# A change to a kernel

A Trainium2 kernel in raw Bass for eight cores. Each change is traced through the code before it is run; then its result is given, and at the end why.

## The reference

~~~python
import numpy as np
import jax
import jax.numpy as jnp
def _softmax(x, axis=-1):
    return jax.nn.softmax(x, axis=axis)
def _gelu(x):
    return jax.nn.gelu(x, approximate=True)
def _silu(x):
    return jax.nn.silu(x)
def _sigmoid(x):
    return jax.nn.sigmoid(x)
def _layernorm(x, axis=-1, eps=1e-5):
    m = jnp.mean(x, axis=axis, keepdims=True)
    v = jnp.var(x, axis=axis, keepdims=True)
    return (x - m) / jnp.sqrt(v + eps)
def _scatter_add(tgt, idx, src, axis=0):
    return tgt.at[idx].add(src)
def _segment_sum(src, seg, n):
    return jax.ops.segment_sum(src, seg, n)
kernel_name = 'mk_seq_preln_d1_jaxref_2048_9ac964'
def setup_inputs(seed: int = 0):
    np.random.seed(seed)
    _w = jnp.asarray
    def _L0_attn_setup():
        import jax, jax.numpy as jnp
        import numpy as np
        D_MODEL = 2048
        N_HEADS = 16
        N_KV_HEADS = 4
        HEAD_DIM = D_MODEL // N_HEADS
        ROPE_BASE = 10000.0
        def _rope_tables(T, head_dim):
            half = head_dim // 2
            theta = 1.0 / ROPE_BASE ** (jnp.arange(half, dtype=jnp.float32) / half)
            m = jnp.arange(T, dtype=jnp.float32)
            freqs = jnp.outer(m, theta)
            return (jnp.cos(freqs), jnp.sin(freqs))
        def _apply_rope(x, cos, sin):
            half = x.shape[-1] // 2
            x1, x2 = (x[..., :half], x[..., half:])
            cos = cos[None, None, :, :]
            sin = sin[None, None, :, :]
            return jnp.concatenate([x1 * cos - x2 * sin, x1 * sin + x2 * cos], axis=-1)
        key = jax.random.key(seed)
        ks = jax.random.split(key, 5)
        B, T = (4, 2048)
        x = jax.random.normal(ks[0], (B, T, D_MODEL), dtype=jnp.float32)
        Wq = jax.random.normal(ks[1], (D_MODEL, N_HEADS * HEAD_DIM), dtype=jnp.float32) * 0.02
        Wk = jax.random.normal(ks[2], (D_MODEL, N_KV_HEADS * HEAD_DIM), dtype=jnp.float32) * 0.02
        Wv = jax.random.normal(ks[3], (D_MODEL, N_KV_HEADS * HEAD_DIM), dtype=jnp.float32) * 0.02
        Wo = jax.random.normal(ks[4], (N_HEADS * HEAD_DIM, D_MODEL), dtype=jnp.float32) * (0.02 / np.sqrt(2.0))
        return {'x': x, 'Wq': Wq, 'Wk': Wk, 'Wv': Wv, 'Wo': Wo}
    _L0_attn_in = _L0_attn_setup()
    def _L0_ffn_setup():
        import jax, jax.numpy as jnp
        import numpy as np
        TOP_K = 8
        NEG_INF = -1000000000.0
        key = jax.random.key(seed)
        ks = jax.random.split(key, 6)
        B, S, H, I, E, G, GS = (1, 2048, 2048, 1408, 64, 8, 8)
        sc = 0.02
        return {'hidden_states': jax.random.normal(ks[0], (B, S, H), jnp.float32), 'gate_w': jax.random.normal(ks[1], (E, H), jnp.float32) * sc, 'mask_up_w': jax.random.normal(ks[2], (G, H, GS), jnp.float32) * sc, 'gate_proj_w': jax.random.normal(ks[3], (G, I, H), jnp.float32) * sc, 'up_proj_w': jax.random.normal(ks[4], (G, I, H), jnp.float32) * sc, 'down_proj_w': jax.random.normal(ks[5], (G, H, I), jnp.float32) * sc, 'inv_map': jnp.arange(G * GS, dtype=jnp.int64).reshape(G, GS)}
    _L0_ffn_in = _L0_ffn_setup()
    _d = {
        "L0_attn_x": _L0_attn_in["x"],
        "L0_attn_Wq": _L0_attn_in["Wq"],
        "L0_attn_Wk": _L0_attn_in["Wk"],
        "L0_attn_Wv": _L0_attn_in["Wv"],
        "L0_attn_Wo": _L0_attn_in["Wo"],
        "L0_ffn_gate_w": _L0_ffn_in["gate_w"],
        "L0_ffn_mask_up_w": _L0_ffn_in["mask_up_w"],
        "L0_ffn_gate_proj_w": _L0_ffn_in["gate_proj_w"],
        "L0_ffn_up_proj_w": _L0_ffn_in["up_proj_w"],
        "L0_ffn_down_proj_w": _L0_ffn_in["down_proj_w"],
        "L0_ffn_inv_map": _L0_ffn_in["inv_map"],
    }
    _x0 = _d["L0_attn_x"]
    _d["L0_attn_x"] = jax.random.normal(jax.random.fold_in(jax.random.key(seed), 1), (4, 2048, 2048), dtype=_x0.dtype)
    del _x0
    return _d
def reference(L0_attn_x, L0_attn_Wq, L0_attn_Wk, L0_attn_Wv, L0_attn_Wo, L0_ffn_gate_w, L0_ffn_mask_up_w, L0_ffn_gate_proj_w, L0_ffn_up_proj_w, L0_ffn_down_proj_w, L0_ffn_inv_map):
    def _L0_attn_ref(x, Wq, Wk, Wv, Wo):
        import jax, jax.numpy as jnp
        import numpy as np
        D_MODEL = 2048
        N_HEADS = 16
        N_KV_HEADS = 4
        HEAD_DIM = D_MODEL // N_HEADS
        ROPE_BASE = 10000.0
        def _rope_tables(T, head_dim):
            half = head_dim // 2
            theta = 1.0 / ROPE_BASE ** (jnp.arange(half, dtype=jnp.float32) / half)
            m = jnp.arange(T, dtype=jnp.float32)
            freqs = jnp.outer(m, theta)
            return (jnp.cos(freqs), jnp.sin(freqs))
        def _apply_rope(x, cos, sin):
            half = x.shape[-1] // 2
            x1, x2 = (x[..., :half], x[..., half:])
            cos = cos[None, None, :, :]
            sin = sin[None, None, :, :]
            return jnp.concatenate([x1 * cos - x2 * sin, x1 * sin + x2 * cos], axis=-1)
        B, T, C = x.shape
        groups = N_HEADS // N_KV_HEADS
        q = (x @ Wq).reshape(B, T, N_HEADS, HEAD_DIM).transpose(0, 2, 1, 3)
        k = (x @ Wk).reshape(B, T, N_KV_HEADS, HEAD_DIM).transpose(0, 2, 1, 3)
        v = (x @ Wv).reshape(B, T, N_KV_HEADS, HEAD_DIM).transpose(0, 2, 1, 3)
        cos, sin = _rope_tables(T, HEAD_DIM)
        q = _apply_rope(q, cos, sin)
        k = _apply_rope(k, cos, sin)
        k = jnp.repeat(k, groups, axis=1)
        v = jnp.repeat(v, groups, axis=1)
        scale = 1.0 / np.sqrt(HEAD_DIM)
        scores = jnp.einsum('bhqd,bhkd->bhqk', q, k) * scale
        pos = jnp.arange(T)
        dist = jnp.minimum(pos[None, :] - pos[:, None], 0).astype(jnp.float32)
        slopes = 2.0 ** (-8.0 * jnp.arange(1, N_HEADS + 1, dtype=jnp.float32) / N_HEADS)
        alibi = slopes[:, None, None] * dist[None, :, :]
        scores = scores + alibi[None]
        causal = pos[None, :] > pos[:, None]
        scores = jnp.where(causal[None, None], -jnp.inf, scores)
        weights = jax.nn.softmax(scores, axis=-1)
        out = jnp.einsum('bhqk,bhkd->bhqd', weights, v)
        out = out.transpose(0, 2, 1, 3).reshape(B, T, N_HEADS * HEAD_DIM)
        return out @ Wo
    def _L0_ffn_ref(hidden_states, gate_w, mask_up_w, gate_proj_w, up_proj_w, down_proj_w, inv_map):
        import jax, jax.numpy as jnp
        import numpy as np
        TOP_K = 8
        NEG_INF = -1000000000.0
        B, S, H = hidden_states.shape
        x = hidden_states.reshape(-1, H)
        N = x.shape[0]
        E = gate_w.shape[0]
        scores = jax.nn.softmax(x @ gate_w.T, axis=-1)
        topk_w, topk_idx = jax.lax.top_k(scores, TOP_K)
        w_e = jnp.zeros((N, E), x.dtype).at[jnp.arange(N)[:, None], topk_idx].add(topk_w)
        flat = w_e[:, inv_map]
        scalar = flat.sum(-1)
        soft = jax.nn.softmax(jnp.where(flat == 0, NEG_INF, flat), axis=-1)
        xg = x[:, None, :] + jnp.einsum('ngi,ghi->ngh', soft, mask_up_w)
        g = jnp.einsum('ngh,gih->ngi', xg, gate_proj_w)
        u = jnp.einsum('ngh,gih->ngi', xg, up_proj_w)
        a = jax.nn.silu(g) * u
        d = jnp.einsum('ngi,ghi->ngh', a, down_proj_w)
        y = jnp.einsum('ng,ngh->nh', scalar, d)
        return y.reshape(B, S, H)
    x = L0_attn_x
    x = x + _L0_attn_ref(_layernorm(x, axis=-1), L0_attn_Wq, L0_attn_Wk, L0_attn_Wv, L0_attn_Wo)
    x = x + _L0_ffn_ref(_layernorm(x, axis=-1), L0_ffn_gate_w, L0_ffn_mask_up_w, L0_ffn_gate_proj_w, L0_ffn_up_proj_w, L0_ffn_down_proj_w, L0_ffn_inv_map)
    return x
~~~

## The kernel

This version passes the check below. Parts that the changes do not touch are left out, as marked.

~~~python
import numpy as np
import ml_dtypes
import concourse.bass as bass
import concourse.mybir as mybir
from concourse.bass_utils import run_bass_kernel_spmd
try:
    from concourse import compiler_utils as _cu
    _flags = _cu.get_compiler_flags()
    _nf = [f.replace("--enable-ldw-opt=false", "--enable-ldw-opt=true")
           for f in _flags]
    if _nf != _flags:
        _cu.set_compiler_flags(_nf)
except Exception:
    pass
F32 = mybir.dt.float32
# ... lines 16 to 19 left out
AX = mybir.AxisListType
BF = ml_dtypes.bfloat16
B, T, D = 4, 2048, 2048
NH, NKV, HD = 16, 4, 128
# ... lines 24 to 29 stand in the diff
HEADS = [15, 5, 14, 4, 13, 3, 12, 2, 11, 1, 10, 6, 9, 7, 8, 0]
def _key_tiles(h):
    n_own = sum(1 for d in range(8) if _SLOPES[h] * max(256 * d - 127, 0) < 150.0)
    n_oth = sum(1 for d in range(8) if _SLOPES[h] * (256 * d + 1) < 150.0)
    out = []
    for d in range(0, 8, 2):
        for kb, n in ((0, n_own), (8, n_oth)):
# ... lines 37 to 39 left out
            elif n - d == 1:
# ... lines 41 to 45 left out
def _f32(a):
    return np.ascontiguousarray(a, dtype=np.float32)
def stage_host(inputs):
    x = np.asarray(inputs["L0_attn_x"], dtype=np.float32)
    gate_w = _f32(inputs["L0_ffn_gate_w"])
    mask_up = _f32(inputs["L0_ffn_mask_up_w"])
    inv_map = np.asarray(inputs["L0_ffn_inv_map"]).astype(np.int32)
    muta = np.ascontiguousarray(mask_up.transpose(0, 2, 1).reshape(G * GS, D))
    gmask = np.zeros((4, 32, 8), np.float32)
# ... lines 55 to 63 stand in the diff
        "Wk": _f32(_f32(inputs["L0_attn_Wk"]).reshape(16, 128, 4, 128).transpose(2, 1, 0, 3)),
        "Wv": _f32(_f32(inputs["L0_attn_Wv"]).reshape(2, 8, 128, 512).transpose(0, 2, 1, 3)),
        "Wo": _f32(_f32(inputs["L0_attn_Wo"]).reshape(16, 128, 4, 512).transpose(2, 1, 0, 3)),
        "gate_w": gate_w,
        "mutaT": muta,
        "wgu": wgu, "wdn": wdn,
        "inv_flat": inv_map.reshape(1, E),
        "IDN_F32": np.eye(128, dtype=np.float32),
        "ones_row": np.ones((1, 64), np.float32),
        "iota64": np.arange(64, dtype=np.float32).reshape(64, 1),
        "Sg8": gmask,
    }
    slopes = 2.0 ** (-8.0 * np.arange(1, NH + 1, dtype=np.float32) / NH)
    kpos = np.arange(128, dtype=np.float32) - 63.5
    alibi = np.zeros((128, NH, 2, 8), np.float32)
# ... lines 79 to 113 left out
AV_FIRST = {}
# ... lines 115 to 121 left out
    until, at = [], 8.0
    for t in range(NT):
        rates = [(need - at) / (m - t + 1) for m, need in marks if m >= t]
        at = min(at + max(rates + [0.0]), 8.0 * min(TILES[t][0] + NQT, NH))
        until.append(int(at + 0.999))
    return until
Q_UNTIL = _q_parts_until()
def _ot_after():
    after, nxt = {}, 0
# ... lines 131 to 139 left out
def build():
    nc = bass.Bass("TRN2", target_bir_lowering=False)
    dr = {}
    def din(name, shape, dtype):
        dr[name] = nc.dram_tensor(name, list(shape), dtype, kind="ExternalInput").ap()
    din("x_perm", (T, D), F32)
    din("Wq", (16, 128, 16, 128), F32)
# ... lines 147 to 153 stand in the diff
    din("Sg8", (128, 8), F32)
# ... lines 155 to 160 stand in the diff
    ARF = AR.ap().bitcast(F32)
    def bfv(off_b, n):
        assert off_b % 2 == 0
        return ARB[:, off_b // 2: off_b // 2 + n]
    def f32v(off_b, n):
        assert off_b % 4 == 0
        return ARF[:, off_b // 4: off_b // 4 + n]
    XLN = bfv(0, 16 * 2048)
    PSB = [bfv(65536 + 2048 * k, 1024) for k in range(4)]
    QT = [bfv(73728 + 2048 * k, 1024) for k in range(NQT)]
    COS2K = f32v(81920, 2048); SIN2K = f32v(90112, 2048)
    OT = bfv(98304, 16 * 1024)
    KT = bfv(147456, 4 * 2048)
    VA = bfv(163840, 16 * 4 * 130).rearrange("p (tt kv f) -> p tt kv f", kv=4, f=130)
    XL = [f32v(98304 + 8192 * k, 2048) for k in range(4)]
    XN = [bfv(131072 + 4096 * k, 2048) for k in range(2)]
    WV = [bfv(139264, 8 * 512).rearrange("p (hh f) -> p hh f", f=512),
          bfv(192512, 8 * 512).rearrange("p (hh f) -> p hh f", f=512)]
    WK = bfv(65536, 4 * 2048).rearrange("p (kv hh f) -> p kv hh f", hh=16, f=128)
    QCOS = f32v(180480, 512); QSIN = f32v(182528, 512)
    ON = [bfv(184576 + 2048 * k, 1024).rearrange("p (j f) -> p j f", f=128) for k in range(2)]
    RAW = bfv(188672, 1024)
    WSL = [bfv(200704, 2048), bfv(192512, 2048)]
    X1 = f32v(0, 8 * 2048).rearrange("p (tt d) -> p tt d", d=2048)
    XLN2 = bfv(65536, 16 * 1024).rearrange("p (hh t) -> p hh t", t=1024)
    WO = [bfv(131072 + 16384 * k, 16 * 512).rearrange("p (dh n) -> p dh n", n=512) for k in range(2)]
    XT = f32v(163840, 2048).rearrange("p (hh t) -> p hh t", t=128)
# ... lines 188 to 195 left out
    SOFT4 = f32v(176896, 256)
    MX = f32v(175104, 64)
    RST = f32v(175360, 128)
    XNF = f32v(180224, 2048)
# ... lines 200 to 207 stand in the diff
    def cst(nbytes):
        nonlocal co
        o = co
# ... lines 211 to 213 left out
    SOFTT = bfv(alibi_off, 2048).rearrange("p (u t) -> p u t", t=1024)
    ALIBI = f32v(alibi_off, 256)
    TRI = bfv(alibi_off + 1024, 128)
    IDNB = bfv(alibi_off + 1280, 128)
# ... lines 218 to 220 left out
    SOFTG = bfv(softg_off, 1024)
# ... lines 222 to 233 left out
    PS = [nc.alloc_psum_tensor(f"PS{k}", [128, 1024], F32).ap() for k in range(4)]
# ... lines 235 to 245 left out
    x_r = dr["x_perm"].rearrange("(tt p) d -> tt p d", p=128)
    x_c = dr["x_perm"].rearrange("(tt p) (dc n) -> tt dc p n", p=128, n=512)
    o_r = out.rearrange("(tt p) d -> tt p d", p=128)
    BANK = [PS[k // 2][:, (k % 2) * 512:(k % 2) * 512 + 512] for k in range(8)]
    SETA = (PS[0], PS[1])
    SETB = (PS[2], PS[3])
    XBANK = [PS[0].bitcast(BF16)[:, 1024 * k:1024 * k + 1024] for k in range(2)]
    QBANK = BANK[7]
    QBANK_BF = PS[3].bitcast(BF16)[:, 1024:2048]
    def sem(name):
        return nc.alloc_semaphore(name)
    const_ld = sem("const_ld"); inv_ld = sem("inv_ld")
    gw_ld = sem("gw_ld"); muta_ld = sem("muta_ld")
    x_ld = [sem(f"x_ld{k}") for k in range(4)]
    xb_ld = [sem(f"xb_ld{k}") for k in range(4)]
    wv_ld = sem("wv_ld"); wk_ld = [sem(f"wk_ld{k}") for k in range(4)]
# ... lines 262 to 268 stand in the diff
    ln_ln = sem("ln_ln"); ln_rstd = sem("ln_rstd"); ln_nmr = sem("ln_nmr")
    x_normed = sem("x_normed"); x_tposed = sem("x_tposed"); xln_done = sem("xln_done")
    v_mm = sem("v_mm"); v_done = sem("v_done"); v_ones = sem("v_ones"); v_ready = sem("v_ready")
    k_mm = sem("k_mm"); k_raw = sem("k_raw")
    k_cos = sem("k_cos"); k_sin = sem("k_sin"); k_done = sem("k_done")
    q_mm = sem("q_mm"); q_raw = sem("q_raw")
    q_cos = sem("q_cos"); q_sin = sem("q_sin"); q_done = sem("q_done")
    sc_done = sem("sc_done"); p_exp = sem("p_exp"); av_done = sem("av_done")
    o_recip = sem("o_recip"); o_norm = sem("o_norm"); o_tposed = sem("o_tposed"); ot_done = sem("ot_done")
    inv_mm = sem("inv_mm"); pid_done = sem("pid_done")
    gw_mm = sem("gw_mm"); gw_done = sem("gw_done")
    wo_mm = sem("wo_mm"); x1_add = sem("x1_add"); x1_st = sem("x1_st"); x1_mv = sem("x1_mv")
    ln2_ln = sem("ln2_ln"); ln2_rstd = sem("ln2_rstd"); ln2_nmr = sem("ln2_nmr")
    xn_done = sem("xn_done"); xn_tposed = sem("xn_tposed"); xt_done = sem("xt_done")
    xln2_done = sem("xln2_done")
    lg_mm = sem("lg_mm"); lgt_done = sem("lgt_done"); lg_tposed = sem("lg_tposed"); lg_done = sem("lg_done")
    rt_max = sem("rt_max"); rt_neg = sem("rt_neg")
    rt_sum = sem("rt_sum"); rt_exp = sem("rt_exp"); rt_wu = sem("rt_wu"); rt_rs = sem("rt_rs")
    rt_ws = sem("rt_ws"); ws_done = sem("ws_done"); rt_e2 = sem("rt_e2"); rt_n2 = sem("rt_n2")
    rt_den = sem("rt_den"); soft_done = sem("soft_done"); soft_tposed = sem("soft_tposed")
    softt_done = sem("softt_done")
# ... lines 290 to 295 stand in the diff
              (IOTA64[0:64, :], dr["iota64"]),
              (SG8, dr["Sg8"])]
    NCONST = 16 * len(CONSTS)
    def sync_program(sy):
        sy.dma_start(out=IDNB, in_=dr["IDN_BF"]).then_inc(id_ld, 16)
        for tt in range(16):
            if tt >= 4:
                sy.wait_ge(x_normed, tt - 3)
            sy.dma_start(out=XL[tt % 4], in_=x_r[tt]).then_inc(x_ld[tt % 4], 16)
            if tt == 3:
                for dst, src in CONSTS:
                    sy.dma_start(out=dst, in_=src).then_inc(const_ld, 16)
            if tt % 3 == 1 and tt >= 4:
                c = tt // 3 - 1
                cols = slice(512 * c, 512 * c + 512)
                sy.dma_start(out=COS2K[:, cols], in_=dr["COS2_K"][:, cols]).then_inc(tab_ld[c], 16)
                sy.dma_start(out=SIN2K[:, cols], in_=dr["SIN2_K"][:, cols]).then_inc(tab_ld[c], 16)
        sy.wait_ge(o_norm, 3 * NH)
        sy.dma_start(out=GWRAW[0:64, :], in_=dr["gate_w"]).then_inc(gw_ld, 16)
        sy.wait_ge(o_tposed, NH)
        for w in range(32):
            dc, tt = w // 8, w % 8
# ... lines 318 to 323 stand in the diff
            sy.dma_start(out=o_r[tt][:, hc * 512:(hc + 1) * 512],
                         in_=X1[:, tt, hc * 512:(hc + 1) * 512]).then_inc(out_st, 16)
        sy.wait_ge(out_st, 32 * 16)
    def gpsimd_program(gp):
        gp.wait_ge(x_ld[2], 16)
        for k in range(2):
            gp.dma_start(out=WV[k], in_=dr["Wv"][k]).then_inc(wv_ld, 16)
        for kv in range(4):
            if kv == 0:
                gp.wait_ge(wv_ld, 32)
            else:
                gp.wait_ge(x_ld[kv - 1], 32)
            gp.dma_start(out=WK[:, kv, :, :], in_=dr["Wk"][kv]).then_inc(wk_ld[kv], 16)
        gp.dma_start(out=INVF[0:1, 0:64], in_=dr["inv_flat"]).then_inc(inv_ld, 16)
        gp.wait_ge(x_ld[3], 48)
        for i in range(NH):
            if i == 1:
                gp.wait_ge(v_mm, 16)
            elif i >= 2:
                gp.wait_ge(q_mm, 2 * (i - 1))
            gp.dma_start(out=WSL[i % 2].rearrange("p (hh q) -> p hh q", q=128),
                         in_=dr["Wq"][HEADS[i]]).then_inc(wq_ld[i % 2], 16)
        for dc in range(4):
            if dc == 1:
                gp.wait_ge(sc_done, NT)
# ... lines 349 to 356 stand in the diff
            for r in range(4):
# ... lines 358 to 382 stand in the diff
                    gp.wait_ge(down_mm, 8 * (m + 1))
                    fetch_down(m + 2)
    def tensor_program(te):
        te.wait_ge(id_ld, 16)
        def x_transpose(tt):
            te.wait_ge(x_normed, tt + 1)
            for half in range(2):
# ... lines 390 to 392 left out
                for j in range(8):
                    hh = 8 * half + j
                    ins = nc.tensor.transpose(XBANK[half][:, j * 128:(j + 1) * 128],
                                              XN[tt % 2][:, hh * 128:(hh + 1) * 128], IDNB)
                ins.then_inc(x_tposed, 1)
        def v_tile(tt):
# ... lines 399 to 403 left out
            for hh in range(16):
                ins = nc.tensor.matmul(BANK[2 + tt % 2], XLN[:, hh * 2048 + tt * 128:hh * 2048 + tt * 128 + 128],
                                       WV[hh // 8][:, hh % 8, :], start=(hh == 0), stop=(hh == 15))
            ins.then_inc(v_mm, 1)
        def k_unit(u):
# ... lines 409 to 414 left out
            for hh in range(16):
                ins = nc.tensor.matmul(BANK[4 + u % 3], WK[:, kv, hh, :],
                                       XLN[:, hh * 2048 + c * 512:hh * 2048 + c * 512 + 512],
                                       start=(hh == 0), stop=(hh == 15))
            ins.then_inc(k_mm, 1)
        def q_part(k):
# ... lines 421 to 426 left out
            for hh in range(4 * part, 4 * part + 4):
                ins = nc.tensor.matmul(
# ... lines 429 to 433 left out
        def scores(t):
# ... lines 435 to 447 left out
            for m in range(m0, m1):
# ... lines 449 to 452 left out
                ins = nc.tensor.matmul(sc[:, at:at + n], KT[:, key:key + 128],
# ... lines 454 to 456 left out
        def weighted_values(t):
# ... lines 458 to 461 left out
            for dd in range(nd):
# ... lines 463 to 465 left out
                for m in _keys_at(tile, dd):
                    j = m + d + dd
                    first = (t, dd, m) == AV_FIRST[i, j // 3]
# ... lines 469 to 471 left out
                    ins = nc.tensor.matmul(BANK[4 + j // 3][:, (j % 3) * 129:(j % 3) * 129 + 129],
# ... lines 473 to 475 left out
        def turn_output(i):
# ... lines 477 to 481 left out
            for j in range(8):
                ins = nc.tensor.transpose(QBANK_BF[:, j * 128:(j + 1) * 128], ON[i % 2][:, j, :], IDNB)
# ... lines 484 to 496 left out
        for t in range(NT + 2):
            if t < NT:
                scores(t)
                parts = range(Q_UNTIL[t - 1] if t else 8, Q_UNTIL[t])
                first = next((k for k in parts if k % 4 == 0), Q_UNTIL[t])
# ... lines 502 to 515 left out
        def gate_w_turned():
# ... lines 517 to 520 left out
            for hh in range(16):
                if hh >= 8 and hh % 4 == 0:
                    te.wait_ge(gw_done, hh // 4 - 1)
                ins = nc.tensor.matmul(BANK[3 + (hh // 4) % 2][:, (hh % 4) * 128:(hh % 4) * 128 + 128],
# ... lines 525 to 528 left out
        def wo_tile(w):
# ... lines 530 to 536 left out
            for dh in range(16):
                ins = nc.tensor.matmul(BANK[w % 3], OT[:, dh * 1024 + tt * 128:dh * 1024 + tt * 128 + 128],
                                       WO[dc % 2][:, dh, :], start=(dh == 0), stop=(dh == 15))
            ins.then_inc(wo_mm, 1)
        def xn_transpose(tt):
            te.wait_ge(xn_done, tt + 1)
            for q in range(4):
# ... lines 544 to 548 left out
                for j in range(4):
                    hh = 4 * q + j
                    ins = nc.tensor.transpose(BANK[3 + q % 2][:, j * 128:(j + 1) * 128],
                                              XNF[:, hh * 128:(hh + 1) * 128], IDNF)
                ins.then_inc(xn_tposed, 1)
        def router(tt):
# ... lines 555 to 557 left out
            for hh in range(16):
                ins = nc.tensor.matmul(BANK[5][:, 0:128], GWT2[:, hh, :], XT[:, hh, :],
                                       start=(hh == 0), stop=(hh == 15))
            ins.then_inc(lg_mm, 1)
        def router_transpose(tt):
# ... lines 563 to 565 left out
            nc.tensor.transpose(BANK[6][:, 0:128], LGT, IDNF).then_inc(lg_tposed, 1)
        def soft_transpose(tt):
            te.wait_ge(soft_done, 2 * tt + 2)
            if tt >= 1:
                te.wait_ge(softt_done, tt)
            for u in range(2):
                ins = nc.tensor.matmul(BANK[7][:, u * 128:u * 128 + 128],
                                       SOFT4[:, 128 * u:128 * u + 128], IDNF, is_transpose=True, start=(u == 0), stop=True, skip_group_check=True)
            ins.then_inc(soft_tposed, 1)
# ... lines 575 to 578 left out
        for tt in range(8):
# ... lines 580 to 596 left out
        def xg_pair(g, p):
            n = g * 8 + p
            if p == 0:
                te.wait_ge(softg_done, g + 1)
                if g % 4 == 0:
                    te.wait_ge(muta_ld, 64 * (g // 4 + 1))
# ... lines 603 to 637 stand in the diff
                for tt in range(8):
                    t = 32 * g + 8 * hc + tt
                    k = 8 * hc + tt
                    if k >= 4:
# ... lines 642 to 656 stand in the diff
        def x_stats(tt):
            ve.wait_ge(x_ld[tt % 4], 16 * (tt // 4 + 1))
            if tt >= 8:
                ve.wait_ge(x_mv, tt - 7)
# ... lines 661 to 670 left out
            ve.tensor_scalar(out=nmean1(tt), in0=mv1(tt, 0), scalar1=-1.0, scalar2=None,
                             op0=ALU.mult).then_inc(x_neg, 1)
        def k_rope(u):
            c, kv = u // 4, u % 4
            raw = RAW[:, (u % 2) * 512:(u % 2) * 512 + 512]
            cols = slice(c * 512, c * 512 + 512)
# ... lines 677 to 680 left out
            ve.tensor_copy(out=raw, in_=BANK[4 + u % 3]).then_inc(k_raw, 1)
# ... lines 682 to 684 left out
            ve.tensor_tensor(out=QCOS, in0=raw, in1=COS2K[:, cols], op=ALU.mult).then_inc(k_cos, 1)
            ve.tensor_tensor(out=QSIN[0:64, :], in0=raw[64:128, :], in1=SIN2K[64:128, cols],
                             op=ALU.mult).then_inc(k_sin, 1)
            ve.tensor_tensor(out=QSIN[64:128, :], in0=raw[0:64, :], in1=SIN2K[0:64, cols],
                             op=ALU.mult).then_inc(k_sin, 1)
            ve.wait_ge(k_cos, u + 1)
            ve.wait_ge(k_sin, 2 * u + 2)
            ve.tensor_tensor(out=KT[:, kv * 2048 + c * 512:kv * 2048 + c * 512 + 512], in0=QCOS, in1=QSIN,
                             op=ALU.add).then_inc(k_done, 1)
# ... lines 694 to 705 left out
        ve.tensor_scalar(out=VA[:, 8, :, :], in0=VA[:, 8, :, :], scalar1=OTH0, scalar2=None,
                         op0=ALU.mult).then_inc(v_ready, 1)
# ... lines 708 to 717 left out
        def q_rope(n):
            i, c = n // 2, n % 2
            cols = slice(c * 512, c * 512 + 512)
# ... lines 721 to 766 left out
        ve.tensor_copy(out=PID[0:64, 0:64], in_=IDNF[0:64, 0:64]).then_inc(pid_done, 1)
# ... lines 768 to 864 left out
        for tt in range(8):
# ... lines 866 to 890 left out
        def softg(g):
            if g >= 1:
                ve.wait_ge(xg_mm, g * 8)
            else:
                ve.wait_ge(softt_done, 8)
            ve.tensor_scalar(out=SOFTG, in0=SOFTT[:, g // 4, :], scalar1=SG8[:, g:g + 1],
                             scalar2=None, op0=ALU.mult).then_inc(softg_done, 1)
        def xg_pair(g, p):
# ... lines 899 to 919 stand in the diff
                for tt in range(8):
                    k = 8 * hc + tt
                    t = 32 * g + k
                    dst = X1[:, tt, hc * 512:(hc + 1) * 512]
                    ve.wait_ge(down_mm, t + 1)
                    if g >= 1:
# ... lines 926 to 933 stand in the diff
            if tt >= 4:
                se.wait_ge(x_normed, tt - 3)
                se.wait_ge(ln_nmr, tt - 3)
# ... lines 937 to 953 left out
        def v_evict(tt):
            se.wait_ge(v_mm, tt + 1)
            se.copy(out=VA[:, tt, :, 0:128],
                    in_=BANK[2 + tt % 2].rearrange("p (kv f) -> p kv f", f=128)).then_inc(v_done, 1)
# ... lines 958 to 970 left out
        def output_turned(i):
            se.wait_ge(o_tposed, i + 1)
            se.copy(out=OT[:, HEADS[i] * 1024:(HEADS[i] + 1) * 1024], in_=QBANK_BF).then_inc(ot_done, 1)
# ... lines 974 to 998 left out
        for q in range(4):
            se.wait_ge(gw_mm, q + 1)
            se.copy(out=GWT2[:, 4 * q:4 * q + 4, :],
                    in_=BANK[3 + q % 2].rearrange("p (a b) -> p a b", b=128)).then_inc(gw_done, 1)
# ... lines 1003 to 1012 left out
        def xln2(tt):
            se.wait_ge(xt_done, 4 * tt + 4)
            se.copy(out=XLN2[:, :, tt * 128:(tt + 1) * 128], in_=XT).then_inc(xln2_done, 1)
# ... lines 1016 to 1030 left out
        for tt in range(8):
# ... lines 1032 to 1034 left out
            if tt >= 2:
                router_exp(tt - 2)
                router_exp2(tt - 2)
        xln2(7)
# ... lines 1039 to 1052 stand in the diff
            sync_program(sy)
        @blk.gpsimd
        def _(gp):
            gpsimd_program(gp)
        @blk.tensor
        def _(te):
            tensor_program(te)
        @blk.vector
        def _(ve):
            vector_program(ve)
        @blk.scalar
        def _(se):
            scalar_program(se)
    return nc
def kernel(**inputs):
    shared, per_core = stage_host(inputs)
# ... lines 1069 to 1082 left out
~~~

## The check

Each version is built for the chip and then run in the instruction-level simulator with its race detector on. The run must end, and the outputs must be finite and agree with the reference within bounds. A version can fail by a data race, a semaphore race, a deadlock, NaN or inf, wrong values, a read of memory that it has not written, or a refusal by the build. The simulator fills memory that was never written with NaN and refuses most reads of bytes that still belong to an earlier tile. The race detector takes semaphore waits and drains, with what follows from them, as order. Queue order serves between TensorE's matmuls and transposes, except in the row-tile case below; on another engine it does not order a compute instruction's write after an earlier compute instruction's read, whatever the distance. It also counts as data races, when nothing orders them, two engines on one PSUM bank and 32-partition quadrant, reads included; two matmuls from different row tiles of one tiling mode into one bank and quadrant; and two Pool instructions in which different Q7 cores both read or both write the same 16 partitions, the cores being counted from each operand's start partition. A wait on an engine's compute instruction covers its earlier compute instructions. Most reads of SBUF or PSUM bytes last written under another tensor's name are refused, padding included.

## Change 1, to the kernel above

~~~diff
--- before.py
+++ after.py
@@ -24,6 +24,7 @@
 G, I, E, GS = 8, 1408, 64, 8
 NI = 11
 OWN, TOWN = 8, 1024
+NCL = 2
 C_SCALE = float(1.0 / np.sqrt(128.0))
 EPS = 1e-5
 _SLOPES = 2.0 ** (-8.0 * np.arange(1, NH + 1) / NH)
@@ -55,9 +56,12 @@
     for g in range(8):
         gmask[:, (g % 4) * 8:(g % 4 + 1) * 8, g] = 1.0
     gmask = gmask.reshape(128, 8)
-    wgu = np.empty((G, NI, 128, 2, 16, 128), np.float32)
+    wgu = np.empty((G, NI, 2, 128, 2, 8, 128), np.float32)
     for k, name in enumerate(("L0_ffn_gate_proj_w", "L0_ffn_up_proj_w")):
-        wgu[:, :, :, k] = _f32(inputs[name]).reshape(G, NI, 128, 16, 128).transpose(0, 1, 4, 3, 2)
+        w = _f32(inputs[name]).reshape(G, NI, 128, 2, 8, 128).transpose(0, 1, 5, 3, 4, 2)
+        for kh in range(2):
+            wgu[:, :, kh if k == 0 else 1 - kh, :, k] = w[:, :, :, kh]
+    wgu = wgu.reshape(G, NI, 2, 128, 2, 1024)
     wdn = _f32(_f32(inputs["L0_ffn_down_proj_w"]).reshape(G, 4, 512, NI, 128).transpose(0, 1, 4, 3, 2))
     shared = {
         "Wq": _f32(_f32(inputs["L0_attn_Wq"]).reshape(16, 128, 16, 128).transpose(2, 1, 0, 3)),
@@ -147,7 +151,7 @@
     din("Wk", (4, 128, 16, 128), F32); din("Wv", (2, 128, 8, 512), F32)
     din("Wo", (4, 128, 16, 512), F32)
     din("gate_w", (E, D), F32); din("mutaT", (64, D), F32)
-    din("wgu", (G, NI, 128, 2, 16, 128), F32); din("wdn", (G, 4, 128, NI, 512), F32)
+    din("wgu", (G, NI, 2, 128, 2, 1024), F32); din("wdn", (G, 4, 128, NI, 512), F32)
     din("inv_flat", (1, E), I32)
     din("IDN_F32", (128, 128), F32)
     din("ones_row", (1, 64), F32); din("iota64", (64, 1), F32)
@@ -155,6 +159,7 @@
     din("COS2_K", (128, T), F32); din("SIN2_K", (128, T), F32)
     din("alibi", (128, 256), F32); din("tri_neg", (128, 128), BF16)
     din("IDN_BF", (128, 128), BF16); din("oth0_valid", (128, 1), F32)
+    xs = nc.dram_tensor("xs", [16, 128, TOWN], BF16, kind="Internal").ap()
     out = nc.dram_tensor("out", [TOWN, D], F32, kind="ExternalOutput").ap()
     AR = nc.alloc_sbuf_tensor("AR", [128, 212352], mybir.dt.uint8)
     ARB = AR.ap().bitcast(BF16)
@@ -200,8 +205,16 @@
     XB = [f32v(188416 + 2048 * k, 512) for k in range(4)]
     GWT2 = f32v(196608, 2048).rearrange("p (hh e) -> p hh e", e=128)
     XG = bfv(98304, 16 * 1024)
-    APR = bfv(131072, NI * 1024)
-    GU = [bfv(153600 + 8192 * k, 4096).rearrange("p (w hh q) -> p w hh q", w=2, q=128) for k in range(3)]
+    XGB = XG.rearrange("p (hh tc n) -> p hh tc n", tc=2, n=512)
+    B11, B12, B21, B22 = XGB[:, 0:8, 0], XGB[:, 0:8, 1], XGB[:, 8:16, 0], XGB[:, 8:16, 1]
+    EB = [bfv(131072 + 8192 * k, 4096).rearrange("p (hh n) -> p hh n", n=512) for k in range(3)]
+    APR = bfv(65536, NI * 1024)
+    TM1, TM5, TU2, TU3 = (f32v(88064 + 2048 * k, 512) for k in range(4))
+    XR = [bfv(88064 + 2048 * k, 1024) for k in range(4)]
+    GU = [bfv(155648 + 8192 * k, 4096).rearrange("p (hf b f) -> p hf b f", hf=2, b=2) for k in range(2)]
+    A11, A22 = [GU[k][:, 0, 0] for k in range(2)], [GU[k][:, 0, 1] for k in range(2)]
+    A12, A21 = [GU[k][:, 1, 0] for k in range(2)], [GU[k][:, 1, 1] for k in range(2)]
+    SP, SQ, SR = (bfv(172032 + 2048 * k, 1024) for k in range(3))
     DN = [bfv(178176 + 11264 * k, NI * 512).rearrange("p (it n) -> p it n", n=512) for k in range(2)]
     MUTA = bfv(200704, 2048)
     co = 204800
@@ -262,7 +275,8 @@
     id_ld = sem("id_ld"); tab_ld = [sem(f"tab_ld{k}") for k in range(4)]
     wq_ld = [sem("wq_ld0"), sem("wq_ld1")]
     wo_ld = [sem("wo_ld0"), sem("wo_ld1")]
-    gu_ld = [sem(f"gu_ld{k}") for k in range(3)]
+    gu_ld = [[sem(f"gu_ld{k}_{h}") for h in range(2)] for k in range(2)]
+    xs_st = sem("xs_st"); xr_ld = [sem(f"xr_ld{k}") for k in range(4)]
     dn_ld = [sem("dn_ld0"), sem("dn_ld1")]
     out_st = sem("out_st")
     x_stat = sem("x_stat"); x_mv = sem("x_mv"); x_neg = sem("x_neg")
@@ -290,6 +304,13 @@
     softg_done = sem("softg_done"); xg_mm = sem("xg_mm"); xg_done = sem("xg_done")
     gu_mm = sem("gu_mm"); sil_done = sem("sil_done"); apr_done = sem("apr_done")
     down_mm = sem("down_mm"); y_add = sem("y_add")
+    e_sum = sem("e_sum"); b12_dif = sem("b12_dif")
+    s1_sum = sem("s1_sum"); s2_dif = sem("s2_dif"); s4_dif = sem("s4_dif"); a21_dif = sem("a21_dif")
+    st_mm = sem("st_mm"); m5_out = sem("m5_out"); m1_out = sem("m1_out")
+    u2_sum = sem("u2_sum"); u3_sum = sem("u3_sum")
+    c12_sum = sem("c12_sum"); c21_sum = sem("c21_sum"); c22_sum = sem("c22_sum")
+    def apr_after(n):
+        return n + 1 if n < NCL else NCL + 2 * (n + 1 - NCL)
     CONSTS = [(OTH0, dr["oth0_valid"]), (IDNF, dr["IDN_F32"]),
               (ONESROW[0:1, :], dr["ones_row"]),
               (ALIBI, dr["alibi"]), (TRI, dr["tri_neg"]),
@@ -318,6 +339,18 @@
             if w >= 4:
                 sy.wait_ge(x1_add, w - 3)
             sy.dma_start(out=XB[w % 4], in_=x_c[tt, dc]).then_inc(xb_ld[w % 4], 16)
+        for tt in range(8):
+            sy.wait_ge(xln2_done, tt + 1)
+            sy.dma_start(out=xs.rearrange("hh p t -> p hh t")[:, :, tt * 128:(tt + 1) * 128],
+                         in_=XLN2[:, :, tt * 128:(tt + 1) * 128]).then_inc(xs_st, 16)
+        sy.wait_ge(xs_st, 16 * 8)
+        for g in range(1, G):
+            for j in range(16):
+                if j == 0:
+                    sy.wait_ge(apr_done, apr_after(g * NI - 1))
+                elif j >= 4:
+                    sy.wait_ge(xg_done, 16 * g + j - 3)
+                sy.dma_start(out=XR[j % 4], in_=xs[j // 2 + 8 * (j % 2)]).then_inc(xr_ld[j % 4], 16)
         for m in range(32):
             hc, tt = m // 8, m % 8
             sy.wait_ge(y_add, (G - 1) * 32 + m + 1)
@@ -349,8 +382,8 @@
             elif dc >= 2:
                 gp.wait_ge(wo_mm, 8 * (dc - 1))
             gp.dma_start(out=WO[dc % 2], in_=dr["Wo"][dc]).then_inc(wo_ld[dc % 2], 16)
-        def fetch_gate_up(n):
-            gp.dma_start(out=GU[n % 3], in_=dr["wgu"][n // NI, n % NI]).then_inc(gu_ld[n % 3], 16)
+        def fetch_gate_up(n, h):
+            gp.dma_start(out=GU[n % 2][:, h], in_=dr["wgu"][n // NI, n % NI, h]).then_inc(gu_ld[n % 2][h], 16)
         def fetch_down(m):
             gp.dma_start(out=DN[m % 2], in_=dr["wdn"][m // 4, m % 4]).then_inc(dn_ld[m % 2], 16)
         def fetch_mask_up(half):
@@ -358,25 +391,32 @@
                 gp.dma_start(out=MUTA[32 * r:32 * r + 32, :],
                              in_=dr["mutaT"][32 * half:32 * half + 32, :]).then_inc(muta_ld, 16)
         gp.wait_ge(wo_mm, 32)
-        fetch_gate_up(0)
+        for h in range(2):
+            fetch_gate_up(0, h)
         gp.wait_ge(lg_mm, 8)
         gp.wait_ge(xln2_done, 8)
         fetch_mask_up(0)
-        fetch_gate_up(1)
+        for h in range(2):
+            fetch_gate_up(1, h)
         fetch_down(0)
         fetch_down(1)
-        gp.wait_ge(softt_done, 8)
-        gp.wait_ge(ws_done, 8)
-        fetch_gate_up(2)
         for g in range(G):
             for i in range(NI):
                 n = g * NI + i
                 if n == 3 * NI:
                     gp.wait_ge(xg_mm, 32)
                     fetch_mask_up(1)
-                if n + 3 < G * NI:
+                if n < NCL:
                     gp.wait_ge(gu_mm, n + 1)
-                    fetch_gate_up(n + 3)
+                    for h in range(2):
+                        fetch_gate_up(n + 2, h)
+                elif n + 2 < G * NI:
+                    gp.wait_ge(a21_dif, n - NCL + 1)
+                    gp.wait_ge(st_mm, 7 * (n - NCL) + 2)
+                    fetch_gate_up(n + 2, 0)
+                    gp.wait_ge(s4_dif, n - NCL + 1)
+                    gp.wait_ge(st_mm, 7 * (n - NCL) + 6)
+                    fetch_gate_up(n + 2, 1)
             for hc in range(4):
                 m = 4 * g + hc
                 if m + 2 < 4 * G:
@@ -603,35 +643,69 @@
             if n >= 1:
                 te.wait_ge(xg_done, 2 * n)
             for r in range(4):
-                hh, tc = 2 * p + r // 2, r % 2
+                hh, tc = p + 8 * (r // 2), r % 2
                 ins = nc.tensor.matmul(BANK[r + 4 if g == 0 else r], MUTA[32 * r:32 * r + 32, hh * 128:(hh + 1) * 128],
                                        SOFTG[32 * r:32 * r + 32, tc * 512:(tc + 1) * 512], start=True, stop=True)
             ins.then_inc(xg_mm, 1)
+        def plain_tile(n):
+            psG, psU = SETA if n % 2 == 0 else SETB
+            k = n % 2
+            for j, hh in enumerate([q // 2 + 8 * (q % 2) for q in range(16)]):
+                if n == 0 and j % 2 == 0:
+                    if j < 14:
+                        xg_pair(0, j // 2 + 1)
+                    else:
+                        te.wait_ge(xg_done, 16)
+                cols = slice((hh % 8) * 128, (hh % 8) * 128 + 128)
+                for ps, w in ((psG, (A11 if hh < 8 else A12)[k]), (psU, (A21 if hh < 8 else A22)[k])):
+                    for tc in range(2):
+                        ins = nc.tensor.matmul(ps[:, tc * 512:(tc + 1) * 512], w[:, cols], XGB[:, hh, tc],
+                                               start=(j == 0), stop=(j == 15))
+            ins.then_inc(gu_mm, 1)
+        def product(bank, w, x, first, need=None):
+            for hh in range(8):
+                if need is not None and hh % 2 == 0:
+                    te.wait_ge(need, hh // 2 + 1)
+                ins = nc.tensor.matmul(bank, w[:, hh * 128:(hh + 1) * 128], x[:, hh, :],
+                                       start=(first and hh == 0), stop=(hh == 7), skip_group_check=True)
+            ins.then_inc(st_mm, 1)
+        def seven_products(n):
+            u, k = n - NCL, n % 2
+            a, b, c, d = BANK[4 * (n % NI % 2):4 * (n % NI % 2) + 4]
+            product(a, A11[k], B11, True)
+            if u == 0:
+                te.wait_ge(e_sum, 12)
+            product(d, A22[k], EB[2], True)
+            te.wait_ge(m1_out, u + 1)
+            product(a, A12[k], B21, False)
+            te.wait_ge(s2_dif, u + 1)
+            product(b, SQ, EB[1], True)
+            te.wait_ge(s1_sum, u + 1)
+            product(c, SR, EB[0], True)
+            te.wait_ge(a21_dif, u + 1)
+            te.wait_ge(u2_sum, u + 1)
+            product(b, A21[k], B12, False, b12_dif if u == 0 else None)
+            te.wait_ge(s4_dif, u + 1)
+            te.wait_ge(m5_out, u + 1)
+            product(c, SP, B22, False)
         xg_pair(0, 0)
         for g in range(G):
             for i in range(NI):
                 n = g * NI + i
-                psG, psU = SETA if i % 2 == 0 else SETB
-                te.wait_ge(gu_ld[n % 3], 16 * (n // 3 + 1))
+                for h in range(2):
+                    te.wait_ge(gu_ld[n % 2][h], 16 * (n // 2 + 1))
                 if i >= 2:
-                    te.wait_ge(apr_done, n - 1)
+                    te.wait_ge(apr_done, apr_after(n - 2))
                 elif i == 0 and g >= 1:
                     te.wait_ge(xg_done, 16 * (g + 1))
+                    te.wait_ge(e_sum, 12 * (g + 1))
+                    te.wait_ge(b12_dif, 4 * (g + 1))
                 elif i == 1 and g >= 1:
                     te.wait_ge(y_add, 32 * g)
-                for hh in range(16):
-                    if n == 0 and hh % 2 == 0:
-                        if hh < 14:
-                            xg_pair(0, hh // 2 + 1)
-                        else:
-                            te.wait_ge(xg_done, 16)
-                    for w, ps in ((0, psG), (1, psU)):
-                        for tc in range(2):
-                            ins = nc.tensor.matmul(
-                                ps[:, tc * 512:(tc + 1) * 512], GU[n % 3][:, w, hh, :],
-                                XG[:, hh * 1024 + tc * 512: hh * 1024 + tc * 512 + 512],
-                                start=(hh == 0), stop=(hh == 15))
-                ins.then_inc(gu_mm, 1)
+                if n < NCL:
+                    plain_tile(n)
+                else:
+                    seven_products(n)
             for hc in range(4):
                 m = 4 * g + hc
                 te.wait_ge(dn_ld[m % 2], 16 * (m // 2 + 1))
@@ -642,15 +716,15 @@
                         te.wait_ge(y_add, t - 3)
                     for it in range(NI):
                         if k == 0 and it == 0:
-                            te.wait_ge(apr_done, g * NI + NI - 1)
+                            te.wait_ge(apr_done, apr_after(g * NI + NI - 2))
                         elif k == 0 and it == NI - 1:
-                            te.wait_ge(apr_done, g * NI + NI)
+                            te.wait_ge(apr_done, apr_after(g * NI + NI - 1))
                         ins = nc.tensor.matmul(
                             BANK[4 + k % 4], APR[:, it * 1024 + tt * 128: it * 1024 + tt * 128 + 128],
                             DN[m % 2][:, it, :], start=(it == 0), stop=(it == NI - 1))
                     ins.then_inc(down_mm, 1)
-                    if g + 1 < G and k % 4 == 0:
-                        xg_pair(g + 1, k // 4)
+                    if g + 1 < G and k % 3 == 2 and k < 24:
+                        xg_pair(g + 1, k // 3)
     def vector_program(ve):
         ve.memset(scr(62), EPS)
         ve.memset(VA[:, :, :, 128:130], 1.0).then_inc(v_ones, 1)
@@ -899,21 +973,102 @@
             ve.wait_ge(xg_mm, g * 8 + p + 1)
             if g == 0 and p == 0:
                 ve.wait_ge(xln2_done, 8)
-            for hh in (2 * p, 2 * p + 1):
-                ve.tensor_tensor(out=XG[:, hh * 1024:(hh + 1) * 1024], in0=(SETA if g else SETB)[hh % 2], in1=XLN2[:, hh, :],
-                                 op=ALU.add).then_inc(xg_done, 1)
+            for r in range(2):
+                hh, j = p + 8 * r, 2 * p + r
+                if g >= 1:
+                    ve.wait_ge(xr_ld[j % 4], 16 * (4 * (g - 1) + j // 4 + 1))
+                ve.tensor_tensor(out=XG[:, hh * 1024:(hh + 1) * 1024], in0=(SETA if g else SETB)[r],
+                                 in1=XR[j % 4] if g else XLN2[:, hh, :], op=ALU.add).then_inc(xg_done, 1)
+        def token_sum(g, q, k):
+            hs = slice(2 * q, 2 * q + 2)
+            if k == 0:
+                ve.wait_ge(xg_done, 16 * g + 4 * q + 4)
+                ve.tensor_tensor(out=EB[0][:, hs], in0=B12[:, hs], in1=B11[:, hs], op=ALU.subtract).then_inc(e_sum, 1)
+            elif k == 1:
+                ve.wait_ge(e_sum, 12 * g + 3 * q + 1)
+                ve.tensor_tensor(out=EB[1][:, hs], in0=B22[:, hs], in1=EB[0][:, hs], op=ALU.subtract).then_inc(e_sum, 1)
+            else:
+                ve.wait_ge(e_sum, 12 * g + 3 * q + 2)
+                ve.tensor_tensor(out=EB[2][:, hs], in0=B21[:, hs], in1=EB[1][:, hs], op=ALU.subtract).then_inc(e_sum, 1)
+        def b22_less_b12(g, q):
+            hs = slice(2 * q, 2 * q + 2)
+            ve.wait_ge(e_sum, 12 * g + 3 * q + 3)
+            ve.tensor_tensor(out=B12[:, hs], in0=B22[:, hs], in1=B12[:, hs], op=ALU.subtract).then_inc(b12_dif, 1)
+        def weights_landed(n):
+            for h in range(2):
+                ve.wait_ge(gu_ld[n % 2][h], 16 * (n // 2 + 1))
+        def s1_of(n):
+            u = n - NCL
+            weights_landed(n)
+            if u >= 1:
+                ve.wait_ge(st_mm, 7 * (u - 1) + 5)
+            ve.tensor_tensor(out=SR, in0=A21[n % 2], in1=A22[n % 2], op=ALU.add).then_inc(s1_sum, 1)
+        def s2_of(n):
+            ve.wait_ge(s1_sum, n - NCL + 1)
+            ve.tensor_tensor(out=SQ, in0=SR, in1=A11[n % 2], op=ALU.subtract).then_inc(s2_dif, 1)
+        def s3_of(n):
+            ve.wait_ge(s1_sum, n - NCL + 1)
+            ve.tensor_tensor(out=A21[n % 2], in0=A11[n % 2], in1=A21[n % 2], op=ALU.subtract).then_inc(a21_dif, 1)
+        def s4_of(n):
+            u = n - NCL
+            if u >= 1:
+                ve.wait_ge(st_mm, 7 * (u - 1) + 7)
+            ve.wait_ge(s2_dif, u + 1)
+            ve.tensor_tensor(out=SP, in0=A12[n % 2], in1=SQ, op=ALU.subtract).then_inc(s4_dif, 1)
+        def plain_up(n):
+            cols = slice(n * 1024, (n + 1) * 1024)
+            ve.wait_ge(sil_done, n + 1)
+            ve.tensor_tensor(out=APR[:, cols], in0=(SETA if n % 2 == 0 else SETB)[1], in1=APR[:, cols],
+                             op=ALU.mult).then_inc(apr_done, 1)
+        def gate_up_tile(n):
+            u, i = n - NCL, n % NI
+            a, b, c, d = BANK[4 * (i % 2):4 * (i % 2) + 4]
+            t1, t2 = slice(i * 1024, i * 1024 + 512), slice(i * 1024 + 512, (i + 1) * 1024)
+            s4_of(n)
+            ve.wait_ge(st_mm, 7 * u + 4)
+            ve.wait_ge(m1_out, u + 1)
+            ve.tensor_tensor(out=TU2, in0=b, in1=TM1, op=ALU.add).then_inc(u2_sum, 1)
+            if n + 1 < G * NI:
+                s1_of(n + 1)
+                s2_of(n + 1)
+                s3_of(n + 1)
+            ve.wait_ge(st_mm, 7 * u + 6)
+            if u >= 1:
+                ve.wait_ge(apr_done, apr_after(n - 1))
+            ve.tensor_tensor(out=TU3, in0=b, in1=TM1, op=ALU.add).then_inc(u3_sum, 1)
+            ve.wait_ge(u2_sum, u + 1)
+            ve.wait_ge(st_mm, 7 * u + 7)
+            ve.tensor_tensor(out=TU2, in0=c, in1=TU2, op=ALU.add).then_inc(c12_sum, 1)
+            ve.wait_ge(u3_sum, u + 1)
+            ve.wait_ge(m5_out, u + 1)
+            ve.tensor_tensor(out=TM5, in0=TM5, in1=TU3, op=ALU.add).then_inc(c22_sum, 1)
+            ve.tensor_tensor(out=TU3, in0=d, in1=TU3, op=ALU.add).then_inc(c21_sum, 1)
+            ve.wait_ge(c21_sum, u + 1)
+            ve.wait_ge(sil_done, NCL + 2 * u + 1)
+            ve.tensor_tensor(out=APR[:, t1], in0=TU3, in1=APR[:, t1], op=ALU.mult).then_inc(apr_done, 1)
+            ve.wait_ge(c22_sum, u + 1)
+            ve.wait_ge(sil_done, NCL + 2 * u + 2)
+            ve.tensor_tensor(out=APR[:, t2], in0=TM5, in1=APR[:, t2], op=ALU.mult).then_inc(apr_done, 1)
         softg(0)
         for p in range(8):
             xg_pair(0, p)
+        for q in range(4):
+            for k in range(3):
+                token_sum(0, q, k)
+        plain_up(0)
+        s1_of(NCL)
+        s2_of(NCL)
+        s3_of(NCL)
+        ve.wait_ge(gu_mm, NCL)
+        for q in range(4):
+            b22_less_b12(0, q)
+        plain_up(1)
         ve.wait_ge(ws_done, 8)
         for g in range(G):
             for i in range(NI):
                 n = g * NI + i
-                psU = (SETA if i % 2 == 0 else SETB)[1]
-                cols = slice(i * 1024, (i + 1) * 1024)
-                ve.wait_ge(sil_done, n + 1)
-                ve.tensor_tensor(out=APR[:, cols], in0=psU, in1=APR[:, cols],
-                                 op=ALU.mult).then_inc(apr_done, 1)
+                if n >= NCL:
+                    gate_up_tile(n)
                 if i == 5 and g + 1 < G:
                     softg(g + 1)
             for hc in range(4):
@@ -926,8 +1081,16 @@
                         ve.wait_ge(y_add, t - 31)
                     ve.scalar_tensor_tensor(out=dst, in0=BANK[4 + k % 4], scalar=WS[:, 8 * tt + g:8 * tt + g + 1],
                                             in1=dst, op0=ALU.mult, op1=ALU.add).then_inc(y_add, 1)
-                    if g + 1 < G and k % 4 == 0:
-                        xg_pair(g + 1, k // 4)
+                    if g + 1 < G:
+                        if k % 3 == 2 and k < 24:
+                            xg_pair(g + 1, k // 3)
+                        q = (k - 6) // 6
+                        if k >= 6 and k % 6 == 0 and q < 4:
+                            token_sum(g + 1, q, 0)
+                            token_sum(g + 1, q, 1)
+                            token_sum(g + 1, q, 2)
+                        if k >= 6 and k % 6 == 1 and q < 4:
+                            b22_less_b12(g + 1, q)
     def scalar_program(se):
         def x_rstd(tt):
             se.wait_ge(x_mv, tt + 1)
@@ -1039,14 +1202,27 @@
         for tt in (6, 7):
             router_exp(tt)
             router_exp2(tt)
-        for n in range(G * NI):
-            i = n % NI
-            psG = (SETA if i % 2 == 0 else SETB)[0]
-            cols = slice(i * 1024, (i + 1) * 1024)
+        se.wait_ge(xs_st, 16 * 8)
+        for n in range(NCL):
             se.wait_ge(gu_mm, n + 1)
-            if n >= NI and i == 0:
-                se.wait_ge(down_mm, 32 * (n // NI))
-            se.activation(APR[:, cols], psG, AF.Silu).then_inc(sil_done, 1)
+            se.activation(APR[:, n * 1024:(n + 1) * 1024], (SETA if n % 2 == 0 else SETB)[0], AF.Silu).then_inc(sil_done, 1)
+        for n in range(NCL, G * NI):
+            g, i, u = n // NI, n % NI, n - NCL
+            a, b, c, d = BANK[4 * (i % 2):4 * (i % 2) + 4]
+            se.wait_ge(st_mm, 7 * u + 1)
+            if u >= 1:
+                se.wait_ge(u3_sum, u)
+            se.copy(out=TM1, in_=a).then_inc(m1_out, 1)
+            if g >= 1 and i == 0:
+                se.wait_ge(down_mm, 32 * g)
+            se.wait_ge(st_mm, 7 * u + 3)
+            se.activation(APR[:, i * 1024:i * 1024 + 512], a, AF.Silu).then_inc(sil_done, 1)
+            se.wait_ge(st_mm, 7 * u + 5)
+            if u >= 1:
+                se.wait_ge(apr_done, apr_after(n - 1))
+            se.copy(out=TM5, in_=c).then_inc(m5_out, 1)
+            se.wait_ge(c12_sum, u + 1)
+            se.activation(APR[:, i * 1024 + 512:(i + 1) * 1024], TU2, AF.Silu).then_inc(sil_done, 1)
     with nc.Block() as blk:
         @blk.sync
         def _(sy):
~~~

### Trace

1. The hunks in order.
- `NCL = 2`.
- Host `wgu` becomes (G, NI, 2, 128, 2, 1024); `din` matches.
- DRAM `xs` is added, [16,128,1024] BF16.
- `XG` is viewed as B11, B12, B21, B22. `EB` takes bytes 131072–155648, `APR` 65536–88064, `TM1/TM5/TU2/TU3` and `XR` 88064–96256. Two `GU` take 155648–172032, `SP/SQ/SR` 172032–178176.
- Semaphores: `gu_ld[k][h]`, `xs_st`, `xr_ld`, and the sum and product counters; `apr_after`.
- Sync stores `XLN2` to `xs` and reloads it into `XR`.
- Pool fetches weight halves.
- TensorE gains `plain_tile`, `product`, `seven_products`; `xg_pair` runs at k = 2, 5, …, 23.
- VectorE gains the sums and `gate_up_tile`. ScalarE gains copies to `TM1`, `TM5` and two Silu per tile.

2. Host layout. Gate kh=0 goes to half 0, b=0, which is A11; gate kh=1 goes to half 1, b=0, which is A12. Up kh=0 goes to half 1, b=1 (A21) and kh=1 to half 0, b=1 (A22). The views `GU[k][:, h, b]` agree.

3. Algebra. SR = A21+A22, SQ = SR−A11, A21 becomes A11−A21, SP = A12−SQ. EB0 = B12−B11, EB1 = B22−EB0, EB2 = B21−EB1, B12 becomes B22−B12. Bank d holds A22·EB2, the negative of Winograd's P4. `TU3 = d + TU3` is then C21, `TM5 + TU3` is C22, `c + TU2` is C12, and a is C11. Values are right.

4. Could a mid-group read spoil the accumulation? Each of a, b, c, d is a whole bank with one `start` per tile. The Trainium skill's PSUM page allows a synchronised read of a partial sum, and engine reads leave the written bits alone. TensorE's second product waits on `m1_out`, `u2_sum` or `m5_out`, so the bank is not shared in time.

5. Bank reuse. Tile n=2 uses banks 0–3 after `apr_after(0)`=1; n=3 uses 4–7 after 2; n=4 waits for 4. At i=9 banks 4–7 are used, and the down product waits `apr_after(g*NI+9)`. Next-group xg starts at k=2 in banks 0–3, after k=0 has waited for i=10. For g≥1, i=0 waits `xg_done` 16(g+1) and i=1 waits `y_add` 32g. Ordered.

6. Weights. For n=2, Pool waits `a21_dif` 1 and `st_mm` 2, covering A11 and A22 reads by P1, P4, s1, s2, s3. Half 1 waits `s4_dif` 1 and `st_mm` 6, covering A12 and A21. TensorE waits 16*(n//2+1) on each half, 32 at n=2. No early overwrite occurs. The last fetch is n=87, issued in trip n=85.

7. Overlay on `XLN2`. ScalarE waits `xs_st` 128, all eight stores, before writing `APR`; `gu_mm` 1 follows `xg_done` 16. `TU2` is first written after `m1_out` 1, which follows the same ScalarE wait. VectorE's own `XLN2` reads are covered by `xg_done` 16 in `token_sum`.

8. `XR`. j=0 waits the last `apr_done` of group g−1, so the `TM` tiles are dead. j=4 waits 16g+1, the add that read slot 0. VectorE waits 16*(4(g−1)+j//4+1), 16 for g=1, j=0. Index `j//2 + 8*(j%2)` equals p+8r. Each slot has its own semaphore, as the DMA page asks.

9. `SP/SQ/SR` overlay router scratch, and `ws_done` is now waited later. `plain_up(0)` precedes `s1_of(2)` and waits `sil_done` 1, which covers earlier ScalarE work; `xg_done` 16 covers earlier VectorE work. `GU[1]` ends at 172032, exactly XT's end, gated by `lg_mm` and `xln2_done`.

10. VectorE hazards in the weight sums. s3 writes A21 after s1 read it: `s1_sum` is waited. `s2_of(n+1)` rewrites SQ after `s4_of(n)` read it: the wait on `s1_sum` u+2 covers the earlier s4. `SR` waits `st_mm` 7(u−1)+5. In `b22_less_b12`, the e_sum wait covers the B12 read. Covered.

11. VectorE hazards in `gate_up_tile`. `TU3` at `u3_sum` waits `apr_done` of the previous tile. Then come:
`ve.tensor_tensor(out=TM5, in0=TM5, in1=TU3, op=ALU.add).then_inc(c22_sum, 1)`
`ve.tensor_tensor(out=TU3, in0=d, in1=TU3, op=ALU.add).then_inc(c21_sum, 1)`
The first reads bytes of `TU3`, the second overwrites the same 2048 bytes. Does anything order them? The waits before the first are `u3_sum` u+1 and `m5_out` u+1; none stands between the two. `ve.wait_ge(c22_sum, u + 1)` comes only later, before the second APR product. By the check, queue order on VectorE does not order a write after an earlier read. So at n=2 (u=0) the read by c22 and the write by c21 are unordered, and the same pair recurs in every one of the 86 tiles.

12. Other temporaries. `TU2` in place waits `u2_sum`; its next write follows the previous `sil_done`. `TM1` waits `u3_sum` u. `TM5` on ScalarE waits `apr_after(n-1)`. These close, so the pair in step 11 stands alone.

13. Progress. P6 needs s2 of the tile, made during the previous one; P7 needs `u2_sum`, which needs `st_mm` 7u+4; `s1_of(n+1)` needs `st_mm` 7u+5 and weights gated on tile n−1; P3 needs `m5_out` and s4. No cycle appears. Each VectorE sum has at most one PSUM input.

14. The algebra, addresses and progress hold. The one fault met is the write of `TU3` behind an unfenced read on VectorE, present on every schedule from the first seven-product tile. The forecast is a reported data race, though the values themselves would probably come out right.

Verdict before the run: it fails with a data race (chance of passing: 12 in 100).

### Result

The version passed the check. It also gave the right result on a Trainium2 chip.

## Why change 1 passed

A near version gave wrong values:

~~~text
output 0 (4, 2048, 2048): relative error 1.073e-01 (under 2e-2 is asked for); farthest at (0, 36, 1704): 0.009988188743591309 for 2.43491268157959
~~~

From that version to this one:

~~~diff
--- before.py
+++ after.py
@@ -60,6 +60,6 @@
     for k, name in enumerate(("L0_ffn_gate_proj_w", "L0_ffn_up_proj_w")):
         w = _f32(inputs[name]).reshape(G, NI, 128, 2, 8, 128).transpose(0, 1, 5, 3, 4, 2)
-        wgu[:, :, k, :, 0] = w[:, :, :, k]
-        wgu[:, :, 1 - k, :, 1] = w[:, :, :, 1 - k]
+        for kh in range(2):
+            wgu[:, :, kh if k == 0 else 1 - kh, :, k] = w[:, :, :, kh]
     wgu = wgu.reshape(G, NI, 2, 128, 2, 1024)
     wdn = _f32(_f32(inputs["L0_ffn_down_proj_w"]).reshape(G, 4, 512, NI, 128).transpose(0, 1, 4, 3, 2))
~~~

Seven products need each weight quarter in its named view: `A11` gate low, `A12` gate high, `A21` up low, `A22` up high. The host line `wgu[:, :, kh if k == 0 else 1 - kh, :, k] = w[:, :, :, kh]` ensures it: matrix `k` always goes to `b = k`, and only the half swaps. This rule comes from the code.

The near version fills every slot with matching shapes. Its `A12` holds up high, `A21` gate high and `A22` up low. So `plain_tile` sums gate low with up high into `psG`, and the Winograd identities also combine wrong quarters. Finite output with relative error 1.073e-01 fits.

The riskiest order is the read of `TU3` by the `c22_sum` add, then its rewrite by the `c21_sum` add, with no wait between. The passing run reported no race, which disagrees with a literal reading of the stated rule; no message says why. The second add also reads the bytes that it rewrites, but nothing printed shows whether the detector goes by that. For the chip, the Trainium skill's TensorE page gives VectorE a strict FIFO queue. The two fp32 adds walk `TU3` in the same order, so the later write likely trails the earlier read. The chip result was right.

The trace in hindsight. Step 11 went wrong. It quoted `ve.tensor_tensor(out=TU3, in0=d, in1=TU3, op=ALU.add).then_inc(c21_sum, 1)` and correctly found no wait between the two adds. It then took the pair for a race, and step 14 called the fault present on every schedule and forecast a report. It treated the second add as a plain overwrite, without weighing that this instruction itself reads the same 512 elements in the same order. Whether that operand is what spared the pair is not printed; the run shows only that the pair was not reported. Step 14 carried the error into the verdict.

The rest holds on a recount: 86 tiles, `apr_after(2)` = 4, `GU` ending at 172032, and the signs in step 3. Step 2 did close the near version's fault, though it never asked what a wrong half-and-matrix pairing would produce.

To carry over. When a weight layout is split into quarters for a Strassen-type product, write out which matrix and half each slot gets, since a permuted filling keeps every shape. On VectorE, one passing run with an in-place add that rewrites bytes just read by the previous add does not show that such pairs are ordered; a wait between them settles it.
